# A change to a kernel

A Trainium2 kernel in raw Bass for eight cores. Each change is traced through the code before it is run; then its result is given, and at the end why.

## The inputs

From the reference program:

~~~python
kernel_name = 'mk_cond_resid_d2_seqx_r8_51d876'
~~~

The reference program's inputs, by name, type and shape, before any split over the cores:

~~~text
x: float32 [8, 128, 256]
cond_2048: float32 [8, 256]
L0_cond_Wq: float32 [128, 128]
L0_cond_Wo: float32 [128, 128]
L1_cond_ada_w: float32 [256, 1536]
L1_cond_ada_b: float32 [1536]
L1_cond_qkv_w: float32 [256, 6144]
L1_cond_qkv_b: float32 [6144]
L1_cond_out_w: float32 [2048, 256]
L1_cond_out_b: float32 [256]
L1_cond_ffn_w1: float32 [256, 1024]
L1_cond_ffn_b1: float32 [1024]
L1_cond_ffn_w2: float32 [1024, 256]
L1_cond_ffn_b2: float32 [256]
~~~

## The kernel

This version passes the check below. Parts that the changes do not touch are left out, as marked.

~~~python
from contextlib import ExitStack
import concourse.bass as bass
from concourse import mybir
F32 = mybir.dt.float32
F32R = mybir.dt.float32r
ALU = mybir.AluOpType
ACT = mybir.ActivationFunctionType
AX = mybir.AxisListType
P = 128
CORES = 8
T = 256
D = 128
NH0, DK = 8, 16
NH1, DH = 16, 128
DIM, INNER, MLP = T, NH1 * DH, 4 * T
KT = DIM // P
NEG = 1e30
LN_EPS = 1e-6
HEAD_ROWS = 32
MASK_ROW = DK
MAX_ROW = DK + 1
TILES = 2
TILE_HEADS = NH0 // TILES
HALF_SCALE1 = float(DH) ** -0.25
PAIRS = NH1 // 2
HPG = 4
GROUPS = NH1 // HPG
MB = MLP // P
AT = 4
V_STEPS = (0, 3, 5)
SPLIT_MB = MB - 2
FIRST_BUSY, LN_BUSY = 6, (4, 3)
X_IN, W_REP, ROLES = 0, T, T + TILES * P
FRONT = ROLES + 3
MASK, TEMB, ADA_B, QKV_B, B1 = 0, T, T + 2, T + 14, T + 62
TABLE = T + 70
GATE_ROWS, OUT_B_ROW, B2_ROW = 0, 2 * DIM, 3 * DIM
def row_roles():
    import numpy as np
    t = np.zeros((P, 3), np.float32)
    for j in range(TILE_HEADS):
        o = j * HEAD_ROWS
        t[o:o + DK, 0] = DK ** -0.5
        t[o + MASK_ROW] = NEG, -NEG, 1.0
        t[o + MAX_ROW, 1] = 1.0
    return t
def build_program(nc, front, table, rows, wo_t, ada_w, w_qk, w_v, w_out, w_1, w_2, out):
    ctx = ExitStack()
    with ctx:
        def sb(name, shape, dt=F32):
            return ctx.enter_context(nc.sbuf_tensor(name, shape, dt))
        semaphores = {}
        def s(name):
            if name not in semaphores:
                semaphores[name] = ctx.enter_context(nc.semaphore("s_" + name))
            return semaphores[name]
        head = sb("head", [P, FRONT])
        x_in = head[:, X_IN:X_IN + T]
        w_rep = head[:, W_REP:ROLES].rearrange("p (g n) -> p g n", g=TILES)
        w_q = head[:, W_REP:ROLES].rearrange("p (h r) -> p h r", r=HEAD_ROWS)[:, :, 0:DK]
        role = head[:, ROLES:ROLES + 3]
        tab = sb("tab", [P, TABLE])
        mask_bc = tab[:, MASK:MASK + T]
        rows_bc = sb("rows_bc", [P, 4 * DIM])
        temb = tab[:, TEMB:TEMB + KT]
        qkv_b = tab[:, QKV_B:QKV_B + 3 * NH1]
        ident = sb("ident", [P, P])
        ada = sb("ada", [P, 3, KT, 2 * DIM])
        temb_wide = sb("temb_wide", [P, KT, P])
        mod = sb("mod", [P, 8])
        mod_b = sb("mod_b", [P, 8])
        gate_bc = sb("gate_bc", [P, 2, DIM])
        gate_bias = sb("gate_bias", [P, 2, DIM])
        epsilon = sb("epsilon", [P, 1])
        stats = sb("stats", [P, 2, 6])
        moments = sb("moments", [P, 2, 2])
        deviation = sb("deviation", [P, 2])
        rstd = sb("rstd", [P, 2])
        w_o = sb("w_o", [P, 2, 2, P])
        ones_c = sb("ones_c", [P, 2, 32])
        ones = nc.const_aps.tensor(1.0, [P, P], F32)
# ... lines 82 to 88 left out
        xm = sb("xm", [P, DIM])
# ... lines 90 to 111 left out
        at = sb("at", [P, AT, 2, D])
        x_gate = sb("x_gate", [P, DIM])
        x_base = sb("x_base", [P, DIM])
        hidden = sb("hidden", [P, MB, D])
        hidden_h = sb("hidden_h", [P, MB, D], F32R)
        hidden_l = sb("hidden_l", [P, MB, D], F32R)
        banks = [ctx.enter_context(nc.psum_tensor(f"bank{i}", [P, 512], F32)) for i in range(8)]
        bank_z, bank_values, bank_warm = banks[4:6], banks[6], banks[7]
        bank_sums, bank_context, bank_out0 = (banks[0], banks[4]), (banks[1], banks[5]), banks[6]
        bank_gates, bank_mod = banks[2], (banks[5], banks[0])
        bank_x1 = banks[4:6]
        bank_qk = banks[0:2]
        bank_v = banks[2]
        bank_s = banks[3:5]
        bank_t, bank_o = (banks[5], banks[0]), banks[7]
        bank_a = [banks[6]] * (PAIRS - 2) + [banks[1], banks[2]]
        bank_x2 = banks[3:5]
        bank_h = [banks[i] for i in (0, 1, 2, 5)]
        bank_f = banks[6]
        def three(pe, dst, ah, al, bh, bl, start, stop):
            pe.matmul(dst, al, bh, start=start, stop=False)
            pe.matmul(dst, ah, bl, start=False, stop=False)
            return pe.matmul(dst, ah, bh, start=False, stop=stop)
        def ln_moments(dve, l, src, ready, count):
            dve.wait_ge(ready, count)
            dve.bn_stats(stats[:, l, :], src).then_inc(s(f"ln_sums{l}"), 1)
            dve.wait_ge(s(f"ln_sums{l}"), 1)
            dve.bn_aggr(moments[:, l, :], stats[:, l, :]).then_inc(s(f"ln_moments{l}"), 1)
        def ln_deviation(act, l):
            if l == 0:
                act.wait_ge(s("epsilon"), 1)
            act.wait_ge(s(f"ln_moments{l}"), 1)
            act.activation(deviation[:, l:l + 1], moments[:, l, 1:2], ACT.Sqrt, bias=epsilon[:, :]).then_inc(s(f"ln_deviation{l}"), 1)
        def ln_normal(dve, l, src):
            dve.wait_ge(s(f"ln_deviation{l}"), 1)
            dve.reciprocal(rstd[:, l:l + 1], deviation[:, l:l + 1]).then_inc(s(f"ln_rstd{l}"), 1)
            dve.wait_ge(s(f"ln_rstd{l}"), 1)
            dve.tensor_scalar(xn[:, :], src, moments[:, l, 0:1], rstd[:, l:l + 1],
                              ALU.subtract, ALU.mult).then_inc(s(f"ln_normal{l}"), 1)
        def ln_turn(pe, l, bank):
            pe.wait_ge(s(f"ln_normal{l}"), 1)
            for k in range(KT):
                pe.transpose(bank[k][:, 0:P], xn[:, k * P:(k + 1) * P], ident[:, :]).then_inc(s(f"ln_turned{l}"), 1)
        def ln_modulate_act(act, l, bank, dst):
            act.wait_ge(s("modulation"), l + 1)
            act.wait_ge(s(f"ln_turned{l}"), 1)
            act.activation(dst[:, 0, :], bank[0][:, 0:P], ACT.Identity, bias=mod[:, 4 * l:4 * l + 1],
                           scale=mod[:, 4 * l + 2:4 * l + 3]).then_inc(s(f"ln_modulated{l}"), 1)
        def ln_modulate_dve(dve, l, bank, dst):
            dve.wait_ge(s("modulation"), l + 1)
            dve.wait_ge(s(f"ln_turned{l}"), 2)
            dve.tensor_scalar(dst[:, 1, :], bank[1][:, 0:P], mod[:, 4 * l + 3:4 * l + 4], mod[:, 4 * l + 1:4 * l + 2],
                              ALU.mult, ALU.add).then_inc(s(f"ln_modulated{l}"), 1)
        blk = ctx.enter_context(nc.Block())
        @blk.sync
        def _(sp):
            def load_ada(part):
                sp.dma_start(ada[:, part, :, :].rearrange("p k n -> p (k n)"), ada_w[part]).then_inc(s(f"ld_ada{part}"), 16)
            def load_qk(p):
                sp.dma_start(wqk[:, p, :, :, :].rearrange("p k w n -> p (k w n)"), w_qk[p])\
                  .then_inc(s(f"ld_qk{p}"), 16)
            def load_chunk(what, g):
                dst = (wv if what == "v" else wo)[:, g, :, :].rearrange("p a n -> p (a n)")
                sp.dma_start(dst, (w_v if what == "v" else w_out)[g]).then_inc(s(f"ld_{what}{g}"), 16)
            sp.dma_start(head[:, :], front).then_inc(s("ld_front"), 16)
            sp.dma_start(tab[:, :], table).then_inc(s("ld_table"), 16)
            sp.wait_ge(s("ld_front"), 16)
            load_ada(0)
            sp.dma_start(w_o[:, :, :, :], wo_t).then_inc(s("ld_w_o"), 16)
            load_qk(0)
            load_ada(1)
            load_qk(1)
            load_chunk("v", 0)
            sp.dma_start(rows_bc[:, :], rows.partition_broadcast(P)).then_inc(s("ld_rows"), 16)
            load_chunk("o", 0)
            load_qk(2)
            load_chunk("v", 1)
            load_qk(3)
            load_chunk("o", 1)
            load_qk(4)
            load_chunk("v", 2)
            load_ada(2)
            sp.wait_ge(s("weighed"), 2)
            sp.wait_ge(s("qk_biased"), 2)
            sp.dma_start(w2.rearrange("p m n -> p (m n)"), w_2).then_inc(s("ld_w2"), 16)
            sp.wait_ge(s("qk_biased"), 3)
            load_qk(5)
            load_chunk("o", 2)
            sp.wait_ge(s("qk_biased"), 4)
            load_qk(6)
            load_chunk("v", 3)
            sp.wait_ge(s("qk_biased"), 5)
            load_qk(7)
            load_chunk("o", 3)
            sp.wait_ge(s("qk_biased"), 6)
            sp.dma_start(w1.rearrange("p k n -> p (k n)"), w_1).then_inc(s("ld_w1"), 16)
            sp.wait_ge(s("result"), 1)
            sp.dma_start(out, result[:, :]).then_inc(s("stored"), 16)
            sp.wait_ge(s("stored"), 16)
        @blk.gpsimd
        def _(pool):
            pool.memset(ident[:, :], 0.0).then_inc(s("zeroed"), 1)
            pool.memset(ones_c[:, :, :], 0.0).then_inc(s("zeroed"), 1)
            pool.wait_ge(s("zeroed"), 2)
            pool.affine_select(out=ident[:, :], in_=ident[:, :], compare_op=ALU.not_equal, fill=1.0, base=0,
                               pattern=[[-1, P]], channel_multiplier=1).then_inc(s("constants"), 1)
            for a in range(2):
                pool.memset(ones_c[:, a, 16 * a:16 * a + 16], 1.0).then_inc(s("constants"), 1)
            pool.memset(max_cols[:, :, :, :], 0.0).then_inc(s("max_columns_zeroed"), 1)
            pool.memset(v_cols[:, :, :, :, :], 0.0).then_inc(s("value_columns_zeroed"), 1)
            pool.memset(epsilon[:, :], LN_EPS).then_inc(s("epsilon"), 1)
            pool.wait_ge(s("ld_table"), 16)
            for l in range(2):
                last = pool.tensor_scalar(mod_b[:, 4 * l:4 * l + 4], tab[:, ADA_B + 6 * l:ADA_B + 6 * l + 4], 1.0, 0.0,
                                          ALU.mult, ALU.add)
            last.then_inc(s("mod_b_copied"), 1)
            pool.wait_ge(s("mod_b_copied"), 1)
            scales = mod_b[:, :].rearrange("p (l i) -> p l i", l=2)[:, :, 2:4]
            pool.tensor_scalar(scales, scales, 1.0, None, ALU.add).then_inc(s("mod_b"), 1)
            pool.tensor_scalar(qk_b[:, :].rearrange("p (h w) -> p w h", w=2),
                               qkv_b[:, 0:2 * NH1].rearrange("p (w h) -> p w h", w=2), HALF_SCALE1, None, ALU.mult)                .then_inc(s("qk_bias"), 1)
            pool.wait_ge(s("ln_modulated0"), KT)
            pool.wait_ge(s("gates_read"), 1)
            pool.wait_ge(s("ld_rows"), 16)
            pool.tensor_tensor(gate_bc[:, :, :].rearrange("p g n -> p (g n)"), gate_bc[:, :, :].rearrange("p g n -> p (g n)"),
                               rows_bc[:, GATE_ROWS:GATE_ROWS + 2 * DIM], ALU.add).then_inc(s("gates"), 1)
            pool.wait_ge(s("gates"), 1)
            for g in range(GROUPS):
                pool.wait_ge(s(f"ld_o{g}"), 16)
                pool.tensor_tensor(wo[:, g, :, :], wo[:, g, :, :],
                                   gate_bc[:, 0, :].unsqueeze(1).to_broadcast([P, HPG, DIM]), ALU.mult)\
                    .then_inc(s("weights_gated"), 1)
            for i in range(SPLIT_MB // 2):
                two = slice(2 * i, 2 * i + 2)
                pool.wait_ge(s("w2_gated"), i + 1)
                pool.tensor_scalar(w2_h[:, two, :], w2[:, two, :], 1.0, 0.0, ALU.mult, ALU.add).then_inc(s("w2_high"), 1)
                pool.wait_ge(s("w2_high"), i + 1)
                pool.tensor_tensor(w2_l[:, two, :], w2[:, two, :], w2_h[:, two, :].bitcast(F32), ALU.subtract)\
                    .then_inc(s("w2_split"), 1)
            pool.wait_ge(s("ln_modulated1"), KT)
            pool.wait_ge(s("x_base"), 1)
            pool.tensor_tensor(x_base[:, :], x_base[:, :], x2[:, :], ALU.add).then_inc(s("x_base"), 1)
        @blk.tensor
        def _(pe):
            def keep_busy(n, bank):
                for _ in range(n):
                    pe.matmul(bank[:, 0:P], ones, ones, start=True, stop=True)
            def queries(g):
                if g == 0:
                    pe.wait_ge(s("ld_front"), 16)
                pe.matmul(bank_z[g][:, 0:T], w_rep[:, g, :], x_in[:, :], start=True, stop=True).then_inc(s("queries"), 1)
            def values():
                for k in range(2):
                    mm = pe.matmul(bank_values[:, k * P:(k + 1) * P], x_in[:, k * P:(k + 1) * P], w_q,
                                   start=True, stop=True)
                mm.then_inc(s("values"), 1)
            def scores_qk(g):
                pe.wait_ge(s("right"), g + 1)
                for k in range(2):
                    for j in range(TILE_HEADS):
                        o = HEAD_ROWS * j
                        if g == 1 and k == 0 and j == 2:
                            pe.wait_ge(s("value_columns"), 1)
                        mm = pe.matmul(banks[TILE_HEADS * g + j][:, k * T:(k + 1) * T],
                                       left[o:o + MAX_ROW, g, k * P:(k + 1) * P], right[o:o + MAX_ROW, g, :],
                                       start=True, stop=True)
                        if k == 1:
                            mm.then_inc(s("scores_q"), 1)
            def max_rows(g):
                pe.wait_ge(s("row_max"), TILE_HEADS * (g + 1))
                if g == 0:
                    pe.wait_ge(s("constants"), 3)
                for k in range(2):
                    mm = pe.transpose(banks[TILE_HEADS * g][:, k * P:(k + 1) * P], max_cols[:, g, k, :], ident[:, :])
                mm.then_inc(s("max_rows"), 1)
            def scores_kq(g):
                pe.wait_ge(s("left_with_max"), g + 1)
                if g == 1:
                    pe.wait_ge(s("modulation"), 1)
                for k in range(2):
                    for j in range(TILE_HEADS):
                        o = HEAD_ROWS * j
                        mm = pe.matmul(banks[TILE_HEADS * g + j][:, k * T:(k + 1) * T],
                                       right[o:o + MAX_ROW + 1, g, k * P:(k + 1) * P],
                                       left_max[o:o + MAX_ROW + 1, g, :], start=True, stop=True)
                        if k == 1:
                            mm.then_inc(s("scores_k"), 1)
            def modulation(l, columns):
                for i in columns:
                    for k in range(KT):
                        mm = pe.matmul(bank_mod[l][:, i:i + 1], ada[:, 2 * l, k, i * P:(i + 1) * P], temb[:, k:k + 1],
                                       start=(k == 0), stop=(k == KT - 1))
                mm.then_inc(s("modulation_products"), 1)
            def gates(k):
                if k == 0:
                    pe.wait_ge(s("temb_wide"), 1)
                    pe.wait_ge(s("ld_ada1"), 16)
                pe.matmul(bank_gates[:, :], temb_wide[:, k, :], ada[:, 1, k, :],
                          start=(k == 0), stop=(k == KT - 1)).then_inc(s("gate_products"), 1)
            def weigh(bank, a, k, columns):
                for half in range(2):
                    for j in range(4):
                        h = 4 * a + j
                        mm = pe.matmul(bank[32 * j:32 * j + 32, 0:P], columns(k, h, half),
                                       exp0[:, h, k, half * P:(half + 1) * P],
                                       start=(k == 0 and half == 0), stop=(k == 1 and half == 1))
                return mm
            def sums(a):
                pe.wait_ge(s("exps"), TILE_HEADS * (a + 1))
                for k in range(2):
                    mm = weigh(bank_sums[a], a, k, lambda k, h, half: ones_c[:, half, :])
                mm.then_inc(s("summed"), 1)
            def context(a):
                for k in range(2):
                    mm = weigh(bank_context[a], a, k, lambda k, h, half: v_cols[:, k, h, half, :])
                mm.then_inc(s("weighed"), 1)
            def add_input():
                pe.wait_ge(s("exps"), NH0 - 1)
                pe.matmul(bank_out0[:, 0:T], ident[:, :], x_in[:, :], start=True, stop=False)
            def project(a):
                pe.wait_ge(s("normalised"), a + 1)
                if a == 0:
                    pe.wait_ge(s("ld_w_o"), 16)
                for half in range(2):
                    mm = pe.matmul(bank_out0[:, half * P:(half + 1) * P], w_o[:, a, half, :], context0[:, a, :],
                                   start=False, stop=(a == 1 and half == 1))
                mm.then_inc(s("projected"), 1)
            def busy_after(h, bank):
                pe.wait_ge(s("row_max"), h)
                keep_busy(2, bank)
# ... lines 342 to 347 left out
            scores_qk(1)
            for h in range(TILE_HEADS - 1):
                busy_after(h + 1, banks[h])
            max_rows(0)
            keep_busy(2, banks[1])
            scores_kq(0)
            busy_after(TILE_HEADS + 2, banks[TILE_HEADS + 1])
            pe.wait_ge(s("ld_ada0"), 16)
            modulation(0, (0, 1))
            max_rows(1)
            modulation(0, (2, 3))
            scores_kq(1)
            sums(0)
            context(0)
            add_input()
            sums(1)
            context(1)
            project(0)
            project(1)
            for k in range(KT):
                gates(k)
            keep_busy(1, bank_warm)
            ln_turn(pe, 0, bank_x1)
            keep_busy(2, bank_warm)
            def project_qk(p):
                pe.wait_ge(s(f"ld_qk{p}"), 16)
                if p >= 2:
                    pe.wait_ge(s("qk_biased"), p - 1)
                for w in range(4):
                    for k in range(KT):
                        mm = pe.matmul(bank_qk[p % 2][:, w * D:(w + 1) * D], wqk[:, p, k, w, :], x1[:, k, :],
                                       start=(k == 0), stop=(k == KT - 1))
                mm.then_inc(s("qk_products"), 1)
            def project_v(g):
                pe.wait_ge(s(f"ld_v{g}"), 16)
                if g:
                    pe.wait_ge(s("v_read"), g)
                else:
                    pe.wait_ge(s("gates_read"), 1)
                for k in range(KT):
                    mm = pe.matmul(bank_v[:, :], x1[:, k, :], wv[:, g, k, :], start=(k == 0), stop=(k == KT - 1))
                mm.then_inc(s("v_products"), 1)
            def scores(p):
                if p >= 2:
                    pe.wait_ge(s("exps1"), p - 1)
                pe.wait_ge(s("qk_biased"), p + 1)
                for a in range(2):
                    mm = pe.matmul(bank_s[p % 2][:, a * D:(a + 1) * D], qk[:, p % 2, 2 * a, :], qk[:, p % 2, 2 * a + 1, :],
                                   start=True, stop=True)
                mm.then_inc(s("scores"), 1)
            def turn(p):
                pe.wait_ge(s("probs"), p + 1)
                if 1 <= p < PAIRS - 1:
                    pe.wait_ge(s("probs_t"), p)
                for a in range(2):
                    mm = pe.transpose(bank_t[p // (PAIRS - 1)][:, a * D:(a + 1) * D], prob[:, p % 2, a, :], ident[:, :])
                mm.then_inc(s("probs_turned"), 1)
            def attend(p):
                pe.wait_ge(s("probs_t"), p + 1)
                pe.wait_ge(s("v_read"), p // 2 + 1)
                if p == 0:
                    pe.wait_ge(s("layer0_kept"), 1)
                if 0 < p < PAIRS - 2:
                    pe.wait_ge(s("attention"), p)
                for a in range(2):
                    j = 2 * (p % 2) + a
                    mm = pe.matmul(bank_a[p][:, a * D:(a + 1) * D], v_sb[:, (p // 2) % 2, j * DH:(j + 1) * DH],
                                   prob_t[:, p % 2, a * D:(a + 1) * D], start=True, stop=True)
                mm.then_inc(s("attended"), 1)
            def out_project(p):
                pe.wait_ge(s("attention"), p + 1)
                if p % 2 == 0:
                    pe.wait_ge(s("weights_gated"), p // 2 + 1)
                for a in range(2):
                    mm = pe.matmul(bank_o[:, 0:DIM], at[:, p % AT, a, :], wo[:, p // 2, 2 * (p % 2) + a, :],
                                   start=(p == 0 and a == 0), stop=(p == PAIRS - 1 and a == 1))
                mm.then_inc(s("out_products"), 1)
            pe.wait_ge(s("ln_modulated0"), KT)
            project_qk(0)
            project_qk(1)
            project_v(0)
            scores(0)
            scores(1)
            for p in range(PAIRS - 2):
                project_qk(p + 2)
                turn(p)
                if p in V_STEPS:
                    project_v(1 + V_STEPS.index(p))
# ... lines 436 to 442 left out
            out_project(PAIRS - 4)
            turn(PAIRS - 1)
            out_project(PAIRS - 3)
            attend(PAIRS - 1)
            out_project(PAIRS - 2)
            out_project(PAIRS - 1)
            pe.wait_ge(s("ld_ada2"), 16)
            modulation(1, range(4))
            keep_busy(LN_BUSY[0], bank_h[1])
            ln_turn(pe, 1, bank_x2)
            keep_busy(LN_BUSY[1], bank_h[1])
            def ffn_in(m):
                if m == 0:
                    pe.wait_ge(s("ln_modulated1"), KT)
                    pe.wait_ge(s("ld_w1"), 16)
                if m >= len(bank_h):
                    pe.wait_ge(s("hidden"), m - len(bank_h) + 1)
                for k in range(KT):
                    mm = pe.matmul(bank_h[m % len(bank_h)][:, 0:D], w1[:, k, m * P:(m + 1) * P], x2_t[:, k, :],
                                   start=(k == 0), stop=(k == KT - 1))
                mm.then_inc(s("hidden_products"), 1)
# ... lines 464 to 483 left out
        def _(act):
# ... lines 485 to 489 left out
            def exponentials(h):
                act.wait_ge(s("scores_k"), h + 1)
                act.activation(exp0[:, h, :, :].rearrange("p k t -> p (k t)"), banks[h][:, :], ACT.Exp)\
                   .then_inc(s("exps"), 1)
            def value_columns():
                act.wait_ge(s("values"), 1)
                act.wait_ge(s("value_columns_zeroed"), 1)
                v = bank_values[:, 0:2 * P].rearrange("p (k h e) -> p k h e", k=2, h=NH0)
                for half in range(2):
                    for k in range(2):
                        last = act.activation(v_cols[:, k, :, half, 16 * half:16 * half + 16], v[:, k, :, :], ACT.Copy)
                last.then_inc(s("value_columns"), 1)
            value_columns()
            for h in range(NH0):
                exponentials(h)
            act.activation(warm[:, 2:3], ones[:, 0:1], ACT.Sqrt)
            ln_deviation(act, 0)
            ln_modulate_act(act, 0, bank_x1, x1)
            act.activation(warm[:, 0:1], ones[:, 0:1], ACT.Exp)
            act.wait_ge(s("gate_products"), KT)
            act.activation(gate_bc[:, :, :].rearrange("p g n -> p (g n)"), bank_gates[:, :], ACT.Copy)\
               .then_inc(s("gates_read"), 1)
            act.activation(xm[:, :], bank_out0[:, 0:T], ACT.Copy).then_inc(s("layer0_kept"), 1)
            def softmax_exp(p):
                act.wait_ge(s("row_max1"), p + 1)
                if p >= 2:
                    act.wait_ge(s("probs_turned"), p - 1)
                    act.wait_ge(s("inverse_sums1"), p - 1)
                for a in range(2):
                    last = act.activation(prob[:, p % 2, a, :], bank_s[p % 2][:, a * D:(a + 1) * D], ACT.Exp,
                                          bias=nmax1[:, p % 2, a:a + 1], scale=1.0, accum_out=sum1[:, p % 2, a:a + 1])
                last.then_inc(s("exps1"), 1)
            def values_out(g):
                act.wait_ge(s("v_products"), g + 1)
                if g >= 2:
                    act.wait_ge(s("attended"), 2 * (g - 1))
                act.activation(v_sb[:, g % 2, :], bank_v[:, :], ACT.Copy).then_inc(s("v_read"), 1)
            def probs_out(p):
                act.wait_ge(s("probs_turned"), p + 1)
                if p >= 2:
                    act.wait_ge(s("attended"), p - 1)
                act.activation(prob_t[:, p % 2, :], bank_t[p // (PAIRS - 1)][:, 0:2 * D], ACT.Copy).then_inc(s("probs_t"), 1)
            values_out(0)
            softmax_exp(0)
# ... lines 534 to 537 left out
                    values_out(1 + V_STEPS.index(p))
                if p == PAIRS - 3:
                    probs_out(PAIRS - 2)
                softmax_exp(p + 2)
            probs_out(PAIRS - 1)
            act.activation(warm[:, 3:4], ones[:, 0:1], ACT.Sqrt)
            ln_deviation(act, 1)
            act.activation(warm[:, 1:2], nmax1[:, 0, 0:1], ACT.Gelu)
            ln_modulate_act(act, 1, bank_x2, x2_t)
            for m in range(MB):
                act.wait_ge(s("hidden_products"), m + 1)
                act.activation(hidden[:, m, :], bank_h[m % len(bank_h)][:, 0:D], ACT.Gelu,
                               bias=tab[:, B1 + m:B1 + m + 1], scale=1.0).then_inc(s("hidden"), 1)
        @blk.vector
        def _(dve):
            def left_operand(g):
                dve.wait_ge(s("queries"), g + 1)
                dve.scalar_tensor_tensor(left[:, g, :], bank_z[g][:, 0:T], role[:, 2:3], mask_bc[:, :], ALU.add, ALU.mult)\
                   .then_inc(s("left"), 1)
            def row_max(h):
                g, j = divmod(h, TILE_HEADS)
                if h == 0:
                    dve.wait_ge(s("max_columns_zeroed"), 1)
                dve.wait_ge(s("scores_q"), h + 1)
                dve.tensor_reduce(max_cols[:, g, :, HEAD_ROWS * j + MAX_ROW],
                                  banks[h][:, :].rearrange("p (k t) -> p k t", k=2), AX.X, ALU.max, negate=True)\
                   .then_inc(s("row_max"), 1)
            def left_with_max(g):
                dve.wait_ge(s("max_rows"), g + 1)
                dve.tensor_tensor(left_max[:, g, :], banks[TILE_HEADS * g][:, 0:T], left[:, g, :], ALU.add)\
                   .then_inc(s("left_with_max"), 1)
            def divide(a):
                dve.wait_ge(s("summed"), a + 1)
                dve.reciprocal(inv_sum0[:, a, :], bank_sums[a][:, 0:P]).then_inc(s("inverse_sums"), 1)
                dve.wait_ge(s("inverse_sums"), a + 1)
                dve.wait_ge(s("weighed"), a + 1)
                dve.tensor_tensor(context0[:, a, :], bank_context[a][:, 0:P], inv_sum0[:, a, :], ALU.mult)\
                   .then_inc(s("normalised"), 1)
            def modulation(l):
                dve.wait_ge(s("modulation_products"), 2 + l)
                if l == 0:
                    dve.wait_ge(s("mod_b"), 1)
                dve.tensor_tensor(mod[:, 4 * l:4 * l + 4], bank_mod[l][:, 0:4], mod_b[:, 4 * l:4 * l + 4], ALU.add)\
                   .then_inc(s("modulation"), 1)
            dve.wait_ge(s("ld_table"), 16)
            for g in range(TILES):
                left_operand(g)
            for h in range(TILE_HEADS + 1):
                row_max(h)
            left_with_max(0)
            for h in range(TILE_HEADS + 1, NH0):
                row_max(h)
            left_with_max(1)
            modulation(0)
            dve.tensor_copy(temb_wide[:, :, :], temb[:, :].unsqueeze(2).to_broadcast([P, KT, P])).then_inc(s("temb_wide"), 1)
            divide(0)
            divide(1)
            ln_moments(dve, 0, bank_out0[:, 0:T], s("projected"), 2)
            ln_normal(dve, 0, bank_out0[:, 0:T])
            ln_modulate_dve(dve, 0, bank_x1, x1)
            def qk_biased(p):
                dve.wait_ge(s("qk_products"), p + 1)
                if p >= 2:
                    dve.wait_ge(s("scores"), p - 1)
                if p == 0:
                    dve.wait_ge(s("qk_bias"), 1)
                dve.scalar_tensor_tensor(qk[:, p % 2, :, :], bank_qk[p % 2][:, :].rearrange("p (w n) -> p w n", w=4), HALF_SCALE1,
                                         qk_b[:, 4 * p:4 * p + 4].unsqueeze(2).to_broadcast([P, 4, D]), ALU.mult, ALU.add)                   .then_inc(s("qk_biased"), 1)
            def softmax_max(p):
                dve.wait_ge(s("scores"), p + 1)
                if p >= 2:
                    dve.wait_ge(s("exps1"), p - 1)
                dve.tensor_reduce(nmax1[:, p % 2, :], bank_s[p % 2][:, 0:2 * D].rearrange("p (a t) -> p a t", a=2),
                                  AX.X, ALU.max, negate=True).then_inc(s("row_max1"), 1)
            def softmax_divide(p):
                dve.wait_ge(s("exps1"), p + 1)
                dve.reciprocal(inv1[:, p % 2, :], sum1[:, p % 2, :]).then_inc(s("inverse_sums1"), 1)
                dve.wait_ge(s("inverse_sums1"), p + 1)
                dve.tensor_tensor(prob[:, p % 2, :, :], prob[:, p % 2, :, :],
                                  inv1[:, p % 2, :].unsqueeze(2).to_broadcast([P, 2, D]), ALU.mult)\
                   .then_inc(s("probs"), 1)
            def attention_biased(p):
                dve.wait_ge(s("attended"), p + 1)
                if p >= AT:
                    dve.wait_ge(s("out_products"), p - AT + 1)
                dve.tensor_tensor(at[:, p % AT, :, :], bank_a[p][:, 0:2 * D].rearrange("p (a n) -> p a n", a=2),
                                  qkv_b[:, 2 * NH1 + 2 * p:2 * NH1 + 2 * p + 2].unsqueeze(2).to_broadcast([P, 2, D]),
                                  ALU.add).then_inc(s("attention"), 1)
            for p in range(2):
                qk_biased(p)
            softmax_max(0)
            softmax_divide(0)
            softmax_max(1)
            qk_biased(2)
            softmax_divide(1)
            def gate_biases():
                dve.wait_ge(s("gates"), 1)
                dve.tensor_tensor(gate_bias[:, :, :], gate_bc[:, :, :],
                                  rows_bc[:, OUT_B_ROW:].rearrange("p (g n) -> p g n", g=2), ALU.mult)\
                   .then_inc(s("gate_bias"), 1)
            def gate_w2(i):
                if i == 0:
                    dve.wait_ge(s("ld_w2"), 16)
                two = slice(2 * i, 2 * i + 2)
                dve.tensor_tensor(w2[:, two, :], w2[:, two, :], gate_bc[:, 1, :].unsqueeze(1).to_broadcast([P, 2, DIM]),
                                  ALU.mult).then_inc(s("w2_gated"), 1)
            def residuals():
                dve.wait_ge(s("gate_bias"), 1)
                dve.wait_ge(s("layer0_kept"), 1)
                dve.tensor_tensor(x_gate[:, :], xm[:, :], gate_bias[:, 0, :], ALU.add).then_inc(s("x_gate"), 1)
                dve.tensor_tensor(x_base[:, :], xm[:, :], gate_bias[:, 1, :], ALU.add).then_inc(s("x_base"), 1)
            for p in range(PAIRS - 2):
                if p:
                    qk_biased(p + 2)
                if p == 0:
                    gate_biases()
                elif p <= MB // 2:
                    gate_w2(p - 1)
                else:
                    residuals()
                softmax_max(p + 2)
                attention_biased(p)
                softmax_divide(p + 2)
            attention_biased(PAIRS - 2)
            attention_biased(PAIRS - 1)
            dve.wait_ge(s("out_products"), PAIRS)
            dve.wait_ge(s("x_gate"), 1)
            dve.tensor_tensor(x2[:, :], bank_o[:, 0:DIM], x_gate[:, :], ALU.add).then_inc(s("attention_out"), 1)
            ln_moments(dve, 1, x2[:, :], s("attention_out"), 1)
            ln_normal(dve, 1, x2[:, :])
            modulation(1)
            ln_modulate_dve(dve, 1, bank_x2, x2_t)
            for m in range(SPLIT_MB):
                dve.wait_ge(s("hidden"), m + 1)
                dve.tensor_copy(hidden_h[:, m, :], hidden[:, m, :]).then_inc(s("hidden_high"), 1)
                dve.wait_ge(s("hidden_high"), m + 1)
                dve.tensor_tensor(hidden_l[:, m, :], hidden[:, m, :], hidden_h[:, m, :].bitcast(F32), ALU.subtract)\
                   .then_inc(s("hidden_low"), 1)
            dve.wait_ge(s("ffn_products"), 1)
            dve.wait_ge(s("x_base"), 2)
            dve.tensor_tensor(result[:, :], bank_f[:, 0:DIM], x_base[:, :], ALU.add).then_inc(s("result"), 1)
def lay_out(inputs):
    import numpy as np
    c = np.ascontiguousarray
    i = {k: np.asarray(v) for k, v in inputs.items()}
    wq_t = i["L0_cond_Wq"].T
    rep = np.zeros((P, NH0, HEAD_ROWS), np.float32)
    rep[:, :, 0:DK] = wq_t.reshape(P, NH0, DK)
    wo_t = np.zeros((4, 2, DK, 2, 2, D), np.float32)
    for half in range(2):
        wo_t[:, half, :, :, half, :] = i["L0_cond_Wo"].T.reshape(2, 4, DK, D).transpose(1, 2, 0, 3)
    ada_w = i["L1_cond_ada_w"].reshape(KT, P, 6, DIM)[:, :, [0, 1, 2, 5, 3, 4]].reshape(KT, P, 3, 2 * DIM).transpose(2, 1, 0, 3)
    ada_w = ada_w.reshape(3, P, KT * 2 * DIM)
    qkv = i["L1_cond_qkv_w"].reshape(KT, P, 3, NH1, DH)
    w_qk = qkv[:, :, 0:2].reshape(KT, P, 2, PAIRS, 2, DH).transpose(3, 1, 0, 4, 2, 5).reshape(PAIRS, P, KT * 4 * DH)
    w_v = qkv[:, :, 2].reshape(KT, P, GROUPS, HPG * DH).transpose(2, 1, 0, 3).reshape(GROUPS, P, KT * HPG * DH)
    w_out = i["L1_cond_out_w"].reshape(GROUPS, HPG, DH, DIM).transpose(0, 2, 1, 3).reshape(GROUPS, P, HPG * DIM)
    shared = {
        "wo_t": wo_t.reshape(P, 2, 2, D),
        "ada_w": c(ada_w),
        "w_qk": c(w_qk), "w_v": c(w_v), "w_out": c(w_out),
        "w_1": c(i["L1_cond_ffn_w1"].reshape(KT, P, MLP).transpose(1, 0, 2).reshape(P, KT * MLP)),
        "w_2": c(i["L1_cond_ffn_w2"].reshape(MB, P, DIM).transpose(1, 0, 2).reshape(P, MB * DIM)),
        "rows": np.concatenate([i["L1_cond_ada_b"][2 * DIM:3 * DIM], i["L1_cond_ada_b"][5 * DIM:6 * DIM],
                                i["L1_cond_out_b"], i["L1_cond_ffn_b2"]]),
    }
    cores = []
    for b in range(CORES):
        front = np.concatenate([i["x"][b], rep.reshape(P, TILES * P), row_roles()], axis=1)
        table = np.concatenate([
            np.broadcast_to(i["cond_2048"][b], (P, T)), i["cond_2048"][b].reshape(KT, P).T,
            i["L1_cond_ada_b"].reshape(12, P).T, i["L1_cond_qkv_b"].reshape(3 * NH1, DH).T,
            i["L1_cond_ffn_b1"].reshape(MB, P).T], axis=1)
        cores.append({"front": c(front), "table": c(table), **shared})
    return cores
def kernel(**inputs):
# ... lines 714 to 718 left out
    aps = {n: nc.dram_tensor(n + "_dram", a.shape, mybir.dt.from_np(a.dtype), kind="ExternalInput").ap()
           for n, a in cores[0].items()}
    aps["out"] = nc.dram_tensor("out_dram", (D, DIM), F32, kind="ExternalOutput").ap()
# ... lines 722 to 726 left out
~~~

## The check

Each version is built for the chip and then run in the instruction-level simulator with its race detector on. The run must end, and the outputs must be finite and agree with the reference within bounds. A version can fail by a data race, a semaphore race, a deadlock, NaN or inf, wrong values, a read of memory that it has not written, or a refusal by the build. The simulator fills memory that was never written with NaN and refuses most reads of bytes that still belong to an earlier tile.

## Change 1, to the kernel above

~~~diff
--- before.py
+++ after.py
@@ -22,6 +22,8 @@
 TILES = 2
 TILE_HEADS = NH0 // TILES
 HALF_SCALE1 = float(DH) ** -0.25
+ROW = 32
+ROWS = P // ROW
 PAIRS = NH1 // 2
 HPG = 4
 GROUPS = NH1 // HPG
@@ -34,7 +36,6 @@
 FRONT = ROLES + 3
 MASK, TEMB, ADA_B, QKV_B, B1 = 0, T, T + 2, T + 14, T + 62
 TABLE = T + 70
-GATE_ROWS, OUT_B_ROW, B2_ROW = 0, 2 * DIM, 3 * DIM
 def row_roles():
     import numpy as np
     t = np.zeros((P, 3), np.float32)
@@ -61,16 +62,17 @@
         role = head[:, ROLES:ROLES + 3]
         tab = sb("tab", [P, TABLE])
         mask_bc = tab[:, MASK:MASK + T]
-        rows_bc = sb("rows_bc", [P, 4 * DIM])
+        row_b = sb("row_b", [P, 2, P])
         temb = tab[:, TEMB:TEMB + KT]
         qkv_b = tab[:, QKV_B:QKV_B + 3 * NH1]
         ident = sb("ident", [P, P])
         ada = sb("ada", [P, 3, KT, 2 * DIM])
-        temb_wide = sb("temb_wide", [P, KT, P])
+        temb_wide = sb("temb_wide", [P, KT, ROW])
+        mod_rows = sb("mod_rows", [P, 2, P])
+        gate_rows = sb("gate_rows", [P, 2, P])
         mod = sb("mod", [P, 8])
         mod_b = sb("mod_b", [P, 8])
         gate_bc = sb("gate_bc", [P, 2, DIM])
-        gate_bias = sb("gate_bias", [P, 2, DIM])
         epsilon = sb("epsilon", [P, 1])
         stats = sb("stats", [P, 2, 6])
         moments = sb("moments", [P, 2, 2])
@@ -118,7 +120,7 @@
         banks = [ctx.enter_context(nc.psum_tensor(f"bank{i}", [P, 512], F32)) for i in range(8)]
         bank_z, bank_values, bank_warm = banks[4:6], banks[6], banks[7]
         bank_sums, bank_context, bank_out0 = (banks[0], banks[4]), (banks[1], banks[5]), banks[6]
-        bank_gates, bank_mod = banks[2], (banks[5], banks[0])
+        bank_rows, bank_mod, bank_gates = (banks[0], banks[3], banks[0]), (banks[1], banks[5]), [banks[i] for i in (3, 4, 5, 7)]
         bank_x1 = banks[4:6]
         bank_qk = banks[0:2]
         bank_v = banks[2]
@@ -182,7 +184,7 @@
             load_ada(1)
             load_qk(1)
             load_chunk("v", 0)
-            sp.dma_start(rows_bc[:, :], rows.partition_broadcast(P)).then_inc(s("ld_rows"), 16)
+            sp.dma_start(row_b[:, :, :].rearrange("p a n -> p (a n)"), rows).then_inc(s("ld_rows"), 16)
             load_chunk("o", 0)
             load_qk(2)
             load_chunk("v", 1)
@@ -228,14 +230,14 @@
             pool.wait_ge(s("mod_b_copied"), 1)
             scales = mod_b[:, :].rearrange("p (l i) -> p l i", l=2)[:, :, 2:4]
             pool.tensor_scalar(scales, scales, 1.0, None, ALU.add).then_inc(s("mod_b"), 1)
+            pool.tensor_scalar(temb_wide[:, :, :], temb[:, :].unsqueeze(2).to_broadcast([P, KT, ROW]), 1.0, None, ALU.mult)\
+                .then_inc(s("temb_wide"), 1)
             pool.tensor_scalar(qk_b[:, :].rearrange("p (h w) -> p w h", w=2),
                                qkv_b[:, 0:2 * NH1].rearrange("p (w h) -> p w h", w=2), HALF_SCALE1, None, ALU.mult)                .then_inc(s("qk_bias"), 1)
             pool.wait_ge(s("ln_modulated0"), KT)
-            pool.wait_ge(s("gates_read"), 1)
-            pool.wait_ge(s("ld_rows"), 16)
-            pool.tensor_tensor(gate_bc[:, :, :].rearrange("p g n -> p (g n)"), gate_bc[:, :, :].rearrange("p g n -> p (g n)"),
-                               rows_bc[:, GATE_ROWS:GATE_ROWS + 2 * DIM], ALU.add).then_inc(s("gates"), 1)
-            pool.wait_ge(s("gates"), 1)
+            pool.wait_ge(s("rows_read"), 2)
+            pool.tensor_tensor(gate_rows[:, 1, :], gate_rows[:, 0, :], row_b[:, 1, :], ALU.mult).then_inc(s("gate_bias_rows"), 1)
+            pool.wait_ge(s("gates"), ROWS)
             for g in range(GROUPS):
                 pool.wait_ge(s(f"ld_o{g}"), 16)
                 pool.tensor_tensor(wo[:, g, :, :], wo[:, g, :, :],
@@ -249,7 +251,6 @@
                 pool.tensor_tensor(w2_l[:, two, :], w2[:, two, :], w2_h[:, two, :].bitcast(F32), ALU.subtract)\
                     .then_inc(s("w2_split"), 1)
             pool.wait_ge(s("ln_modulated1"), KT)
-            pool.wait_ge(s("x_base"), 1)
             pool.tensor_tensor(x_base[:, :], x_base[:, :], x2[:, :], ALU.add).then_inc(s("x_base"), 1)
         @blk.tensor
         def _(pe):
@@ -286,8 +287,6 @@
                 mm.then_inc(s("max_rows"), 1)
             def scores_kq(g):
                 pe.wait_ge(s("left_with_max"), g + 1)
-                if g == 1:
-                    pe.wait_ge(s("modulation"), 1)
                 for k in range(2):
                     for j in range(TILE_HEADS):
                         o = HEAD_ROWS * j
@@ -296,18 +295,34 @@
                                        left_max[o:o + MAX_ROW + 1, g, :], start=True, stop=True)
                         if k == 1:
                             mm.then_inc(s("scores_k"), 1)
-            def modulation(l, columns):
-                for i in columns:
-                    for k in range(KT):
-                        mm = pe.matmul(bank_mod[l][:, i:i + 1], ada[:, 2 * l, k, i * P:(i + 1) * P], temb[:, k:k + 1],
-                                       start=(k == 0), stop=(k == KT - 1))
-                mm.then_inc(s("modulation_products"), 1)
-            def gates(k):
-                if k == 0:
+            def rows_of(part, last=True):
+                if part == 0:
                     pe.wait_ge(s("temb_wide"), 1)
-                    pe.wait_ge(s("ld_ada1"), 16)
-                pe.matmul(bank_gates[:, :], temb_wide[:, k, :], ada[:, 1, k, :],
-                          start=(k == 0), stop=(k == KT - 1)).then_inc(s("gate_products"), 1)
+                pe.wait_ge(s(f"ld_ada{part}"), 16)
+                for k in range(KT):
+                    for j in range(ROWS):
+                        mm = pe.matmul(bank_rows[part][ROW * j:ROW * (j + 1), 0:P], temb_wide[:, k, :],
+                                       ada[:, part, k, j * P:(j + 1) * P], start=(k == 0), stop=(last and k == KT - 1))
+                if last:
+                    mm.then_inc(s("rows"), 1)
+            def gate_rows_of():
+                rows_of(1, last=False)
+                pe.wait_ge(s("ld_rows"), 16)
+                for j in range(ROWS):
+                    mm = pe.matmul(bank_rows[1][ROW * j:ROW * (j + 1), 0:P], ones[ROW * j:ROW * j + 1, 0:ROW],
+                                   row_b[ROW * j:ROW * j + 1, 0, :], start=False, stop=True)
+                mm.then_inc(s("rows"), 1)
+            def turn_modulation(l):
+                pe.wait_ge(s("rows_read"), 1 if l == 0 else 3)
+                pe.transpose(bank_mod[l][:, 0:P], mod_rows[:, l, :], ident[:, :]).then_inc(s("modulation_turned"), 1)
+            def spread():
+                pe.wait_ge(s("rows_read"), 2)
+                pe.wait_ge(s("gate_bias_rows"), 1)
+                for a in range(2):
+                    for j in range(ROWS):
+                        mm = pe.matmul(bank_gates[j][:, a * P:(a + 1) * P], ones[ROW * j:ROW * j + 1, :],
+                                       gate_rows[ROW * j:ROW * j + 1, a, :], start=True, stop=True)
+                mm.then_inc(s("spread"), 1)
             def weigh(bank, a, k, columns):
                 for half in range(2):
                     for j in range(4):
@@ -351,11 +366,10 @@
             max_rows(0)
             keep_busy(2, banks[1])
             scores_kq(0)
-            busy_after(TILE_HEADS + 2, banks[TILE_HEADS + 1])
-            pe.wait_ge(s("ld_ada0"), 16)
-            modulation(0, (0, 1))
+            for h in range(TILE_HEADS + 1, NH0 - 1):
+                busy_after(h + 1, banks[h])
             max_rows(1)
-            modulation(0, (2, 3))
+            keep_busy(2, banks[5])
             scores_kq(1)
             sums(0)
             context(0)
@@ -364,9 +378,10 @@
             context(1)
             project(0)
             project(1)
-            for k in range(KT):
-                gates(k)
-            keep_busy(1, bank_warm)
+            rows_of(0)
+            gate_rows_of()
+            turn_modulation(0)
+            keep_busy(2, bank_warm)
             ln_turn(pe, 0, bank_x1)
             keep_busy(2, bank_warm)
             def project_qk(p):
@@ -382,8 +397,6 @@
                 pe.wait_ge(s(f"ld_v{g}"), 16)
                 if g:
                     pe.wait_ge(s("v_read"), g)
-                else:
-                    pe.wait_ge(s("gates_read"), 1)
                 for k in range(KT):
                     mm = pe.matmul(bank_v[:, :], x1[:, k, :], wv[:, g, k, :], start=(k == 0), stop=(k == KT - 1))
                 mm.then_inc(s("v_products"), 1)
@@ -391,6 +404,8 @@
                 if p >= 2:
                     pe.wait_ge(s("exps1"), p - 1)
                 pe.wait_ge(s("qk_biased"), p + 1)
+                if p == 0:
+                    pe.wait_ge(s("residuals"), ROWS)
                 for a in range(2):
                     mm = pe.matmul(bank_s[p % 2][:, a * D:(a + 1) * D], qk[:, p % 2, 2 * a, :], qk[:, p % 2, 2 * a + 1, :],
                                    start=True, stop=True)
@@ -425,6 +440,7 @@
             pe.wait_ge(s("ln_modulated0"), KT)
             project_qk(0)
             project_qk(1)
+            spread()
             project_v(0)
             scores(0)
             scores(1)
@@ -446,8 +462,8 @@
             attend(PAIRS - 1)
             out_project(PAIRS - 2)
             out_project(PAIRS - 1)
-            pe.wait_ge(s("ld_ada2"), 16)
-            modulation(1, range(4))
+            rows_of(2)
+            turn_modulation(1)
             keep_busy(LN_BUSY[0], bank_h[1])
             ln_turn(pe, 1, bank_x2)
             keep_busy(LN_BUSY[1], bank_h[1])
@@ -502,14 +518,20 @@
             value_columns()
             for h in range(NH0):
                 exponentials(h)
+            def read_rows(part, dst):
+                act.wait_ge(s("rows"), part + 1)
+                act.activation(dst, bank_rows[part][:, 0:P], ACT.Copy).then_inc(s("rows_read"), 1)
             act.activation(warm[:, 2:3], ones[:, 0:1], ACT.Sqrt)
+            read_rows(0, mod_rows[:, 0, :])
             ln_deviation(act, 0)
             ln_modulate_act(act, 0, bank_x1, x1)
+            read_rows(1, gate_rows[:, 0, :])
             act.activation(warm[:, 0:1], ones[:, 0:1], ACT.Exp)
-            act.wait_ge(s("gate_products"), KT)
-            act.activation(gate_bc[:, :, :].rearrange("p g n -> p (g n)"), bank_gates[:, :], ACT.Copy)\
-               .then_inc(s("gates_read"), 1)
             act.activation(xm[:, :], bank_out0[:, 0:T], ACT.Copy).then_inc(s("layer0_kept"), 1)
+            act.wait_ge(s("spread"), 1)
+            for j in range(ROWS):
+                act.activation(gate_bc[:, j // 2, j % 2 * P:(j % 2 + 1) * P], bank_gates[j][:, 0:P], ACT.Copy)\
+                   .then_inc(s("gates"), 1)
             def softmax_exp(p):
                 act.wait_ge(s("row_max1"), p + 1)
                 if p >= 2:
@@ -541,6 +563,7 @@
                 softmax_exp(p + 2)
             probs_out(PAIRS - 1)
             act.activation(warm[:, 3:4], ones[:, 0:1], ACT.Sqrt)
+            read_rows(2, mod_rows[:, 1, :])
             ln_deviation(act, 1)
             act.activation(warm[:, 1:2], nmax1[:, 0, 0:1], ACT.Gelu)
             ln_modulate_act(act, 1, bank_x2, x2_t)
@@ -574,11 +597,11 @@
                 dve.tensor_tensor(context0[:, a, :], bank_context[a][:, 0:P], inv_sum0[:, a, :], ALU.mult)\
                    .then_inc(s("normalised"), 1)
             def modulation(l):
-                dve.wait_ge(s("modulation_products"), 2 + l)
+                dve.wait_ge(s("modulation_turned"), l + 1)
                 if l == 0:
                     dve.wait_ge(s("mod_b"), 1)
-                dve.tensor_tensor(mod[:, 4 * l:4 * l + 4], bank_mod[l][:, 0:4], mod_b[:, 4 * l:4 * l + 4], ALU.add)\
-                   .then_inc(s("modulation"), 1)
+                dve.tensor_tensor(mod[:, 4 * l:4 * l + 4], bank_mod[l][:, 0:P].rearrange("p (j r) -> p j r", j=ROWS)[:, :, 0],
+                                  mod_b[:, 4 * l:4 * l + 4], ALU.add).then_inc(s("modulation"), 1)
             dve.wait_ge(s("ld_table"), 16)
             for g in range(TILES):
                 left_operand(g)
@@ -588,12 +611,11 @@
             for h in range(TILE_HEADS + 1, NH0):
                 row_max(h)
             left_with_max(1)
-            modulation(0)
-            dve.tensor_copy(temb_wide[:, :, :], temb[:, :].unsqueeze(2).to_broadcast([P, KT, P])).then_inc(s("temb_wide"), 1)
             divide(0)
             divide(1)
             ln_moments(dve, 0, bank_out0[:, 0:T], s("projected"), 2)
             ln_normal(dve, 0, bank_out0[:, 0:T])
+            modulation(0)
             ln_modulate_dve(dve, 0, bank_x1, x1)
             def qk_biased(p):
                 dve.wait_ge(s("qk_products"), p + 1)
@@ -623,18 +645,6 @@
                 dve.tensor_tensor(at[:, p % AT, :, :], bank_a[p][:, 0:2 * D].rearrange("p (a n) -> p a n", a=2),
                                   qkv_b[:, 2 * NH1 + 2 * p:2 * NH1 + 2 * p + 2].unsqueeze(2).to_broadcast([P, 2, D]),
                                   ALU.add).then_inc(s("attention"), 1)
-            for p in range(2):
-                qk_biased(p)
-            softmax_max(0)
-            softmax_divide(0)
-            softmax_max(1)
-            qk_biased(2)
-            softmax_divide(1)
-            def gate_biases():
-                dve.wait_ge(s("gates"), 1)
-                dve.tensor_tensor(gate_bias[:, :, :], gate_bc[:, :, :],
-                                  rows_bc[:, OUT_B_ROW:].rearrange("p (g n) -> p g n", g=2), ALU.mult)\
-                   .then_inc(s("gate_bias"), 1)
             def gate_w2(i):
                 if i == 0:
                     dve.wait_ge(s("ld_w2"), 16)
@@ -642,26 +652,31 @@
                 dve.tensor_tensor(w2[:, two, :], w2[:, two, :], gate_bc[:, 1, :].unsqueeze(1).to_broadcast([P, 2, DIM]),
                                   ALU.mult).then_inc(s("w2_gated"), 1)
             def residuals():
-                dve.wait_ge(s("gate_bias"), 1)
                 dve.wait_ge(s("layer0_kept"), 1)
-                dve.tensor_tensor(x_gate[:, :], xm[:, :], gate_bias[:, 0, :], ALU.add).then_inc(s("x_gate"), 1)
-                dve.tensor_tensor(x_base[:, :], xm[:, :], gate_bias[:, 1, :], ALU.add).then_inc(s("x_base"), 1)
+                for j in range(ROWS):
+                    half = slice(j % 2 * P, (j % 2 + 1) * P)
+                    dve.wait_ge(s("gates"), j + 1)
+                    dve.tensor_tensor((x_gate if j < 2 else x_base)[:, half], bank_gates[j][:, P:2 * P], xm[:, half], ALU.add)\
+                       .then_inc(s("residuals"), 1)
+            for p in range(2):
+                qk_biased(p)
+            residuals()
+            softmax_max(0)
+            softmax_divide(0)
+            softmax_max(1)
+            qk_biased(2)
+            softmax_divide(1)
             for p in range(PAIRS - 2):
                 if p:
                     qk_biased(p + 2)
-                if p == 0:
-                    gate_biases()
-                elif p <= MB // 2:
+                if 1 <= p <= MB // 2:
                     gate_w2(p - 1)
-                else:
-                    residuals()
                 softmax_max(p + 2)
                 attention_biased(p)
                 softmax_divide(p + 2)
             attention_biased(PAIRS - 2)
             attention_biased(PAIRS - 1)
             dve.wait_ge(s("out_products"), PAIRS)
-            dve.wait_ge(s("x_gate"), 1)
             dve.tensor_tensor(x2[:, :], bank_o[:, 0:DIM], x_gate[:, :], ALU.add).then_inc(s("attention_out"), 1)
             ln_moments(dve, 1, x2[:, :], s("attention_out"), 1)
             ln_normal(dve, 1, x2[:, :])
@@ -674,7 +689,7 @@
                 dve.tensor_tensor(hidden_l[:, m, :], hidden[:, m, :], hidden_h[:, m, :].bitcast(F32), ALU.subtract)\
                    .then_inc(s("hidden_low"), 1)
             dve.wait_ge(s("ffn_products"), 1)
-            dve.wait_ge(s("x_base"), 2)
+            dve.wait_ge(s("x_base"), 1)
             dve.tensor_tensor(result[:, :], bank_f[:, 0:DIM], x_base[:, :], ALU.add).then_inc(s("result"), 1)
 def lay_out(inputs):
     import numpy as np
@@ -698,8 +713,9 @@
         "w_qk": c(w_qk), "w_v": c(w_v), "w_out": c(w_out),
         "w_1": c(i["L1_cond_ffn_w1"].reshape(KT, P, MLP).transpose(1, 0, 2).reshape(P, KT * MLP)),
         "w_2": c(i["L1_cond_ffn_w2"].reshape(MB, P, DIM).transpose(1, 0, 2).reshape(P, MB * DIM)),
-        "rows": np.concatenate([i["L1_cond_ada_b"][2 * DIM:3 * DIM], i["L1_cond_ada_b"][5 * DIM:6 * DIM],
-                                i["L1_cond_out_b"], i["L1_cond_ffn_b2"]]),
+        "rows": c(np.repeat(np.concatenate([i["L1_cond_ada_b"][2 * DIM:3 * DIM], i["L1_cond_ada_b"][5 * DIM:6 * DIM],
+                                            i["L1_cond_out_b"], i["L1_cond_ffn_b2"]])
+                            .reshape(2, ROWS, P).transpose(1, 0, 2).reshape(ROWS, 2 * P), ROW, axis=0)),
     }
     cores = []
     for b in range(CORES):
~~~

### Trace

1. The diff in order.
- Constants: `ROW = 32`, `ROWS = 4` are added and the row offsets are dropped.
- SBUF: `rows_bc` becomes `row_b` [128,2,128], `temb_wide` shrinks to [128,2,32], `mod_rows` and `gate_rows` are new, `gate_bias` goes. Footprint falls.
- Banks: `bank_rows` = (0,3,0), `bank_mod` = (1,5), `bank_gates` = 3,4,5,7.
- SP: the `rows` load fills `row_b`.
- Pool: makes `temb_wide` and `gate_rows[:, 1]`, waits `gates` at 4, drops one `x_base` wait.
- PE: `rows_of`, `gate_rows_of`, `turn_modulation`, `spread` replace `modulation` and `gates`. Busy matmuls change, the `gates_read` wait goes, and `scores(0)` waits `residuals` at 4.
- ACT: `read_rows` three times, then four `gate_bc` copies.
- DVE: `modulation` reads a strided transpose and moves after `ln_normal`. `residuals` moves early and reads PSUM.
- Host: `rows` becomes [128,256].

2. Does the layout give the right values? `rows` holds 1024 numbers, reshaped (2,4,128), transposed to (4,2,128), and repeated 32 times. Partition 32j therefore holds gate bias chunk j at a=0 and `out_b`/`b2` chunk j at a=1. `ada` part 1 is chunks 2 and 5, so slice `j*P:(j+1)*P` pairs with it: j=0,1 attention gate, j=2,3 MLP gate. After `spread`, column half 0 holds the gate and half 1 holds gate times bias. `gate_bc[:, j // 2, j % 2 * P:...]` and `x_gate if j < 2 else x_base` agree with that. For `mod`, the transpose puts row 32j in column 32j, and `rearrange(...)[:, :, 0]` picks columns 0,32,64,96: shift halves, then scale halves, as `mod_b` expects. Values agree.

3. Are the accumulations sound? In `rows_of(0)`, k=0 issues j=0..3 with start and k=1 issues them without. Each j writes its own 32 partitions. The Trainium skill's PSUM page says a starting matmul clears its bits over the bank times only the quadrants written, so j=1 does not clear j=0. In `gate_rows_of` the third pass has `start=False` on the same columns and adds the bias. In `spread`, a=1 starts in the bank that a=0 used, clearing bits but not data, and nothing accumulates there afterwards. Closed.

4. Are the K=1 matmuls legal? `ones[ROW * j:ROW * j + 1, 0:ROW]` is [1,32], moving `row_b[...]` is [1,128], output 32 partitions from 32j: row tile j, column tile j, starts 0/32/64/96. In `spread` the stationary operand is [1,128] and the output 128 partitions, one bank per j. In `gate_rows_of`, however, four row tiles write bank 3. Is that a collision? The PSUM page reports the measured collision between row tiles on one bank × quadrant; here the quadrants are disjoint. It also quotes AWS's broader caution that different row tiles may not access one bank at once. So some risk remains here, with no shared bytes or quadrant; by the measured rule it is clean.

5. First use of the new banks. `rows_of(0)` writes bank 0, last read by DVE's `inv_sum0` reciprocal; `project(1)` waited `normalised` at 2. Part 1 writes bank 3, last read by ACT's exponential 3; `sums(1)` waited `exps` at 8. `turn_modulation(0)` writes bank 1, which `divide(0)` read, also before `normalised`. `project_v(0)` loses `gates_read`, but bank 2's last reader was exponential 2, covered by `exps` at 8.

6. Handing the banks on. `project_qk(0)` writes bank 0 after `read_rows(0)`: PE waited `rows_read` 1 in `turn_modulation(0)`. `project_qk(1)` writes bank 1, read by DVE's `modulation(0)`; PE waits `ln_modulated0` at 2, and both increments follow `modulation`. `spread` writes 3 after `rows_read` 2, 4 and 5 after `ln_modulated0` 2, and 7 after PE's own warm matmuls. Then ACT reads `bank_gates[j]` and increments `gates`; DVE waits `j + 1` before reading that bank, for j=0, 1, 2 and 3 alike. So ACT is on bank j+1 or later when DVE reads j. `scores(0)` waits `residuals` 4, which frees 3 and 4, and `turn(0)` in bank 5 and `out_project(0)` in bank 7 come after it in PE order.

7. Busy matmuls. `busy_after(6, banks[5])` and `busy_after(7, banks[6])` wait for the row maxima of those heads. Bank 6 held values that ACT read before `value_columns`, which `scores_qk(1)` waited on. `keep_busy(2, banks[5])` follows `max_rows(1)`, which waited `row_max` 8. The removed `modulation` wait in `scores_kq(1)` protected the old use of bank 5; it has no purpose now.

8. Deadlock at the front? PE needs `temb_wide` (Pool, before its `ln_modulated0` wait), `ld_ada0`, `ld_ada1`, `ld_rows`. `rows` reaches 1, ACT copies, `rows_read` 1, PE transposes, `modulation_turned` 1. ACT's `ln_deviation(0)` needs DVE moments only; DVE runs `ln_normal`, then `modulation(0)`; PE then turns `xn`. ACT's `read_rows(1)` needs `rows` 2, already issued. Pool then makes `gate_bias_rows`, PE spreads, ACT copies, DVE finishes `residuals`, and PE passes `scores(0)`. DVE's earlier `qk_biased(0)` and `(1)` need products PE issued before `spread`. No cycle.

9. Are all reads behind writes? Pool reads `row_b[:, 1]` without its own `ld_rows` wait. PE waited `ld_rows` 16 before the matmul raising `rows` to 2, ACT waited on that, and Pool waits `rows_read` 2; the chain covers the whole load. `gate_w2` reads `gate_bc` after DVE itself waited `gates` 4. `x_gate` is read after `out_products` 8, downstream of PE's `residuals` 4 wait. Pool's `x_base` update waits `ln_modulated1` 2; its DVE share follows the same PE chain. `x_base` is now incremented only by Pool, so the final wait at 1 is exact and can only be met by that increment.

10. The tail. `rows_of(2)` writes bank 0, last read by `probs_out(7)`; `attend(7)` waited `probs_t` 8. That wait covers bank 5 for `turn_modulation(1)`, which waits `rows_read` 3. `rows` and `rows_read` each have one incrementing engine, in order 1,2,3. `ffn_in(0)` reuses bank 0 after `rows_read` 3; `ffn_in(3)` uses bank 5 after `ln_modulated1` 2, behind DVE's `modulation(1)`. ACT reaches `read_rows(2)` after `probs_out(7)`, so PE is not starved.

11. Engine rules. Pool's new operands are all SBUF. DVE's `modulation` and `residuals` each take one PSUM tensor. ACT uses `Copy`, which the ScalarE page says is in every table set. DVE's `gate_w2` still runs for i=0..3 at p=1..4, matching Pool's waits 1..3. Parts of ACT, PE and `ffn_out` are left out and are not judged.

12. Weighing: no fault was found. The riskiest new access is the diagonal K=1 accumulation in bank 3, closed by `bank_rows[1][ROW * j:ROW * (j + 1), 0:P]` keeping each row tile in its own quadrant. The early PSUM read in `residuals` is closed by `pe.wait_ge(s("residuals"), ROWS)`. The forecast is a pass.

Verdict before the run: it passes the check (chance of passing: 80 in 100).

### Result

The version passed the check. It also gave the right result on a Trainium2 chip.

## Why change 1 passed

A near version failed with a data race:

~~~text
PsumBankConflict: PSUM bank conflict (core 0): PE WRITE(bank7) and the earlier PE WRITE(bank7) both use PSUM bank 7, partitions 0-31, and nothing orders them: the earlier instruction is PE instruction #174 and engine PE is only synchronized with PE instructions through #155. PSUM collision: two Tensor Engine matmuls from different row tiles (stationary operands at SBUF partitions 0 and 32, tiling mode 32x128) write the same PSUM bank quadrant (partitions 0-127 and 0-127) without ordering. The PE array runs different row tiles of one tiling mode concurrently; on trn2 this is NRT error 1004 (PSUM_COLLISION) at 4 or more fp32 columns per matmul and silently wrong sums at 1-2 columns.
[cut]
~~~

From that version to this one (the hunks that bear on the fault; 8 others are left out):

~~~diff
--- before.py
+++ after.py
@@ -121,5 +121,5 @@
         bank_z, bank_values, bank_warm = banks[4:6], banks[6], banks[7]
         bank_sums, bank_context, bank_out0 = (banks[0], banks[4]), (banks[1], banks[5]), banks[6]
-        bank_rows, bank_mod, bank_gates = (banks[0], banks[3], banks[0]), (banks[1], banks[5]), banks[7]
+        bank_rows, bank_mod, bank_gates = (banks[0], banks[3], banks[0]), (banks[1], banks[5]), [banks[i] for i in (3, 4, 5, 7)]
         bank_x1 = banks[4:6]
         bank_qk = banks[0:2]
@@ -317,13 +316,11 @@
                 pe.wait_ge(s("rows_read"), 1 if l == 0 else 3)
                 pe.transpose(bank_mod[l][:, 0:P], mod_rows[:, l, :], ident[:, :]).then_inc(s("modulation_turned"), 1)
-            def spread(a):
-                if a == 0:
-                    pe.wait_ge(s("rows_read"), 2)
-                else:
-                    pe.wait_ge(s("gate_bias_rows"), 1)
-                    pe.wait_ge(s("gates"), 1)
-                for j in range(ROWS):
-                    mm = pe.matmul(bank_gates[:, j * P:(j + 1) * P], ones[ROW * j:ROW * j + 1, :],
-                                   gate_rows[ROW * j:ROW * j + 1, a, :], start=True, stop=True)
+            def spread():
+                pe.wait_ge(s("rows_read"), 2)
+                pe.wait_ge(s("gate_bias_rows"), 1)
+                for a in range(2):
+                    for j in range(ROWS):
+                        mm = pe.matmul(bank_gates[j][:, a * P:(a + 1) * P], ones[ROW * j:ROW * j + 1, :],
+                                       gate_rows[ROW * j:ROW * j + 1, a, :], start=True, stop=True)
                 mm.then_inc(s("spread"), 1)
             def weigh(bank, a, k, columns):
@@ -408,4 +405,6 @@
                     pe.wait_ge(s("exps1"), p - 1)
                 pe.wait_ge(s("qk_biased"), p + 1)
+                if p == 0:
+                    pe.wait_ge(s("residuals"), ROWS)
                 for a in range(2):
                     mm = pe.matmul(bank_s[p % 2][:, a * D:(a + 1) * D], qk[:, p % 2, 2 * a, :], qk[:, p % 2, 2 * a + 1, :],
@@ -662,14 +653,22 @@
                                   ALU.mult).then_inc(s("w2_gated"), 1)
             def residuals():
-                dve.wait_ge(s("spread"), 2)
                 dve.wait_ge(s("layer0_kept"), 1)
-                dve.tensor_tensor(x_gate[:, :], bank_gates[:, 0:DIM], xm[:, :], ALU.add).then_inc(s("x_gate"), 1)
-                dve.tensor_tensor(x_base[:, :], bank_gates[:, DIM:2 * DIM], xm[:, :], ALU.add).then_inc(s("x_base"), 1)
+                for j in range(ROWS):
+                    half = slice(j % 2 * P, (j % 2 + 1) * P)
+                    dve.wait_ge(s("gates"), j + 1)
+                    dve.tensor_tensor((x_gate if j < 2 else x_base)[:, half], bank_gates[j][:, P:2 * P], xm[:, half], ALU.add)\
+                       .then_inc(s("residuals"), 1)
+            for p in range(2):
+                qk_biased(p)
+            residuals()
+            softmax_max(0)
+            softmax_divide(0)
+            softmax_max(1)
+            qk_biased(2)
+            softmax_divide(1)
             for p in range(PAIRS - 2):
                 if p:
                     qk_biased(p + 2)
-                if p == 0:
-                    residuals()
-                elif p <= MB // 2:
+                if 1 <= p <= MB // 2:
                     gate_w2(p - 1)
                 softmax_max(p + 2)
~~~

The likeliest place to break was `spread()`. Its K=1 matmuls take `ones[ROW * j:ROW * j + 1, :]` from partitions 0, 32, 64 and 96, so they run in four different row tiles. Each writes all 128 partitions.

The deciding rule stands in the message and on the Trainium skill's PSUM page. Row tiles of one tiling mode run concurrently, and two of them may not write one bank and quadrant without ordering.

The near version put all four in `banks[7]`, at disjoint columns `bank_gates[:, j * P:(j + 1) * P]`. Disjoint columns do not help. The message names starts 0 and 32 in mode 32x128, which are j=0 and j=1; likely those of `spread(0)`.

Here `[banks[i] for i in (3, 4, 5, 7)]` with `bank_gates[j][:, a * P:(a + 1) * P]` gives each row tile its own bank. The second pass returns to that bank with the same row tile.

All four of these banks have other uses as well. `pe.wait_ge(s("residuals"), ROWS)` holds `scores(0)` until DVE has read all four. `dve.wait_ge(s("gates"), j + 1)` keeps DVE behind ACT in each bank.

`gate_rows_of` also uses four row tiles in bank 3, but each writes only its own quadrant; the detector accepted that and the chip result was right.

The trace in hindsight. The forecast was right. Step 4 decided it with "one bank per j", which is exactly what the near version lacked. It raised the row-tile collision question only for `gate_rows_of`, though, and step 12 ranked that diagonal write as riskiest. The four `spread` matmuls that cover every quadrant were the real danger. Step 6 closes the banks' hand-over correctly. Two details are wrong without bearing on the result. Step 8 says that ACT's `ln_deviation(0)` needs DVE moments only, but it also waits for Pool's `epsilon`, which Pool sets before its `ln_modulated0` wait, so there is still no cycle. Step 1 puts all three `read_rows` before the `gate_bc` copies, but the third comes after them, as step 10 has it. The result settles step 4's doubt about different row tiles in disjoint quadrants of bank 3: the simulator raised no conflict and the chip's output was right. The parts left out, `ffn_out` among them, were set aside rather than guessed at.

To carry over. When a change broadcasts rows with K=1 matmuls whose stationary operands start at partitions 0, 32, 64 and 96, list the bank and quadrants each row tile writes; different columns of one bank × quadrant do not separate them.
